# A change to a kernel

A Trainium2 kernel in raw Bass. Each change is traced through the code before it is run; then its result is given, and at the end why.

## The inputs

From the reference program:

~~~python
kernel_name = 'mk_prb_d1_jaxref_r8_197b30'
_drawn_inputs = setup_inputs
def setup_inputs(seed: int=0):
    np.random.seed(seed)
    _w = jnp.asarray
    def _L0_attn_setup():
        import jax, jax.numpy as jnp
        import numpy as np
        import math
        HIDDEN = 128
        HEADS = 16
        HEAD_DIM = HIDDEN // HEADS
        key = jax.random.key(seed)
        ks = jax.random.split(key, 7)
        B, S = (2, 256)
        scale = 1.0 / math.sqrt(HIDDEN)
        return {'x': jax.random.normal(ks[0], (B, S, HIDDEN), dtype=jnp.float32), 'Wq': jax.random.normal(ks[1], (HIDDEN, HIDDEN), dtype=jnp.float32) * scale, 'Wk': jax.random.normal(ks[2], (HIDDEN, HIDDEN), dtype=jnp.float32) * scale, 'Wv': jax.random.normal(ks[3], (HIDDEN, HIDDEN), dtype=jnp.float32) * scale, 'Wo': jax.random.normal(ks[4], (HIDDEN, HIDDEN), dtype=jnp.float32) * scale, 'quantum_phase': jax.random.normal(ks[5], (HEADS, HEAD_DIM), dtype=jnp.float32), 'quantum_amplitude': jnp.ones((HEADS, HEAD_DIM), dtype=jnp.float32)}
    _L0_attn_in = _L0_attn_setup()
    def _L0_ffn_setup():
        import jax, jax.numpy as jnp
        import numpy as np
        TOP_K = 2
        key = jax.random.key(seed)
        k1, k2, k3, k4 = jax.random.split(key, 4)
        B, S, H, F, E = (2, 256, 128, 352, 8)
        hidden_states = jax.random.normal(k1, (B, S, H), dtype=jnp.float32)
        wqkv = jax.random.normal(k2, (3 * E, H), dtype=jnp.float32) * 0.02
        w1 = jax.random.normal(k3, (E, 2 * F, H), dtype=jnp.float32) * 0.02
        w2 = jax.random.normal(k4, (E, H, F), dtype=jnp.float32) * 0.02
        return {'hidden_states': hidden_states, 'wqkv': wqkv, 'w1': w1, 'w2': w2}
    _L0_ffn_in = _L0_ffn_setup()
    _d = {'L0_attn_x': _L0_attn_in['x'], 'L0_attn_Wq': _L0_attn_in['Wq'], 'L0_attn_Wk': _L0_attn_in['Wk'], 'L0_attn_Wv': _L0_attn_in['Wv'], 'L0_attn_Wo': _L0_attn_in['Wo'], 'L0_attn_quantum_phase': _L0_attn_in['quantum_phase'], 'L0_attn_quantum_amplitude': _L0_attn_in['quantum_amplitude'], 'L0_ffn_wqkv': _L0_ffn_in['wqkv'], 'L0_ffn_w1': _L0_ffn_in['w1'], 'L0_ffn_w2': _L0_ffn_in['w2']}
    _x0 = _d['L0_attn_x']
    _d['L0_attn_x'] = jax.random.normal(jax.random.fold_in(jax.random.key(seed), 1), (1, 2048, 128), dtype=_x0.dtype)
    del _x0
    return _d
def setup_inputs(seed=0):
    import zlib
    import numpy as np
    out = dict(_drawn_inputs(seed))
    spreads = {'L0_attn_quantum_amplitude': (1.0, 0.6)}
    factors = {'L0_attn_Wq': 3.564,
     'L0_attn_Wk': 3.18,
     'L0_attn_quantum_phase': 3.175,
     'L0_ffn_wqkv': 8.0,
     'L0_ffn_w1': 8.0,
     'L0_ffn_w2': 8.0}
    for name, (base, spread) in spreads.items():
        noise = np.random.default_rng([zlib.crc32(name.encode()), seed]).standard_normal(out[name].shape)
        drawn = base * np.exp(spread * noise) if base else spread * noise
        out[name] = jnp.asarray(drawn.astype(out[name].dtype))
    for name, factor in factors.items():
        out[name] = (out[name] * factor).astype(out[name].dtype)
    return out
~~~

## The kernel

This version passes the check below. Parts that the changes do not touch are left out, as marked.

~~~python
from contextlib import ExitStack
import numpy as np
import concourse.bass as bass
from concourse import mybir
F32 = mybir.dt.float32
BF16 = mybir.dt.bfloat16
ALU = mybir.AluOpType
ACT = mybir.ActivationFunctionType
AX = mybir.AxisListType.X
P = 128
S = 2048
DM = 128
H = 16
D = 8
E = 8
F = 352
NT = S // P
CW = 512
NC = S // CW
FCH = [(0, 128), (128, 128), (256, 96)]
NF = len(FCH)
ROWS = 2 * D
KQ = 6 * ROWS
KS = KQ + 2
STEPS = NT
CREDIT = 2
TURNED = 1
ADDED = NC
ISQ8 = float(1.0 / np.sqrt(D))
TWO_PI = 2.0 * np.pi
PI_A = 6.28125
PI_B = float(np.float32(2.0 ** -20 * np.floor((TWO_PI - PI_A) * 2.0 ** 20)))
PI_C = float(TWO_PI - PI_A - PI_B)
ROUND = 12582912.0
PI_DOWN = 3.1415925
LOWEST = -3.0e38
EPS = 1e-5
SCORE_BANKS, O_BANK, T_BANK, M_BANK = 0, 4, 5, 6
LEAD = 12
def build(nc, x, Wq, Wk, Wv, Wo, phase, amp, wqkv, w1, w2, ident_in, desc_in, cs_in, out):
    scratch = nc.dram_tensor("qk_parts", [2, 3, H, ROWS, S], BF16, kind="Internal").ap()
    x_v = x.rearrange("a (t p) d -> p (a t) d", p=P)
    out_v = out.rearrange("a (t p) d -> p (a t) d", p=P)
    with ExitStack() as ctx:
        def sb(name, shape, dt):
            return ctx.enter_context(nc.sbuf_tensor(name, shape, dt))
        def sem(name):
            return ctx.enter_context(nc.semaphore(name))
        acc = sb("acc", [P, NT, DM], F32)
        xnT = sb("xnT", [P, S + 1], F32)
        big = sb("big", [P, 4, S], F32)
        rotated = [big[:, i, :] for i in range(4)]
        xn = big[:, 3, :].rearrange("p (t d) -> p t d", d=DM)
        probs = big[:, 0:2, :].rearrange("p a (b c n) -> p a b c n", b=2, c=2)
        attn = big[:, 2, :].rearrange("p (t d) -> p t d", d=DM)
        parts = sb("parts", [P, 4, 3, S], BF16)
        cs = sb("cs", [P, S], F32)
        ident = sb("ident", [P, P], F32)
        desc = sb("desc", [P, E], F32)
        wmat = sb("wmat", [P, 4, DM], F32)
        wo_mod = sb("wo_mod", [P, DM], F32)
        wqkv_sb = sb("wqkv_sb", [3 * E, DM], F32)
        wqkvT = sb("wqkvT", [P, 3 * E], F32)
        stats = sb("stats", [P, NT, 6], F32)
        mv = sb("mv", [P, NT, 2], F32)
        ve = sb("ve", [P, 4, NT], F32)
# ... lines 67 to 84 left out
        m4 = sb("m4", [P, NT, NC], F32)
# ... lines 86 to 92 left out
        ps = ctx.enter_context(nc.psum_tensor("ps", [P, 8, CW], F32))
        x_in = [sem(f"x_in{i}") for i in range(4)]
        ident_ld, const_ld, wmat_ld, phase_ld, cs_ld = (sem(n) for n in ("ident_ld", "const_ld", "wmat_ld", "phase_ld", "cs_ld"))
        w_ld = [sem(f"w_ld{i}") for i in range(2)]
        dve_step, var_ready, sd_ready, xn_ready = (sem(n) for n in ("dve_step", "var_ready", "sd_ready", "xn_ready"))
        xt_ps, xt_ready, wrap_ready = (sem(n) for n in ("xt_ps", "xt_ready", "wrap_ready"))
        ang_ready, sin_ready, mod_ready = (sem(n) for n in ("ang_ready", "sin_ready", "mod_ready"))
        wqkv_ps, wqkv_ready, mix_ps, mix_ready = (sem(n) for n in ("wqkv_ps", "wqkv_ready", "mix_ps", "mix_ready"))
        gexp_in, gexp_out, pw_ready = (sem(n) for n in ("gexp_in", "gexp_out", "pw_ready"))
        proj_ps, rot_ready, v_ps, v_ready, ones_ready = (sem(n) for n in ("proj_ps", "rot_ready", "v_ps", "v_ready", "ones_ready"))
        split_step, parts_ready, scratch_wr = (sem(n) for n in ("split_step", "parts_ready", "scratch_wr"))
        tr_ready, wT_ready = sem("tr_ready"), sem("wT_ready")
        a_ready, g_ready, silu_ready, hid_ready, y_ready, y_added = (
            sem(n) for n in ("a_ready", "g_ready", "silu_ready", "hid_ready", "y_ready", "y_added"))
        aug_ld, score_ready, exp_done, pv_done, vh_ready = (
            sem(n) for n in ("aug_ld", "score_ready", "exp_done", "pv_done", "vh_ready"))
        m_ready, m_reduced, mx_ready, mxT_ready, shift_hi, shift_ready, shift_ld = (
            sem(n) for n in ("m_ready", "m_reduced", "mx_ready", "mxT_ready", "shift_hi", "shift_ready", "shift_ld"))
        o_copied, ot_ready, half_ready, sum_ready, rden_ready, attn_ready = (
            sem(n) for n in ("o_copied", "ot_ready", "half_ready", "sum_ready", "rden_ready", "attn_ready"))
        at_ps, at_ready, fin_ps, fin_ready, out_wr, wo_ready = (
            sem(n) for n in ("at_ps", "at_ready", "fin_ps", "fin_ready", "out_wr", "wo_ready"))
        block = ctx.enter_context(nc.Block())
        def head_steps():
            first = [(0, s) for s in range(3)]
            def body(h0, last):
                steps = [(h0, 0, s) for s in range(3, STEPS)] + [(h0 + 1, 1, s) for s in range(STEPS)]
                return steps if last else steps + [(h0 + 2, 0, s) for s in range(3)]
            return [(h, 0, s) for h, s in first], body
        first_steps, pair_steps = head_steps()
        def run_steps(eng, step):
            for h, par, s in first_steps:
                step(h, par, s, True, False)
            with eng.Fori(0, H // 2 - 1) as pr:
                for h, par, s in pair_steps(pr * 2, False):
                    step(h, par, s, False, False)
            for h, par, s in pair_steps(H - 2, True):
                step(h, par, s, False, h == H - 1)
        @block.sync
        def _(sp):
            for i in range(4):
                sp.dma_start(acc[:, 4 * i:4 * i + 4, :], x_v[:, 4 * i:4 * i + 4, :]).then_inc(x_in[i], 16)
            sp.dma_start(ident[:], ident_in).then_inc(ident_ld, 16)
            sp.dma_start(desc[:], desc_in).then_inc(const_ld, 16)
            sp.dma_start(wqkv_sb[:], wqkv).then_inc(const_ld, 16)
            for i, w in enumerate((Wq, Wk, Wv, Wo)):
                sp.dma_start(wmat[:, i, :], w).then_inc(wmat_ld, 16)
            for src, at in ((phase, 0), (amp, 1)):
                for g in range(2):
                    for half in range(2):
                        sp.dma_start(ang[64 * half:64 * half + 64, at, g:g + 1],
                                     src[8 * g:8 * g + 8, :].rearrange("h (d o) -> (h d) o", o=1)).then_inc(phase_ld, 16)
                sp.dma_start(ang[:, at, 2:3], src.rearrange("h (d o) -> (h d) o", o=1)).then_inc(phase_ld, 16)
            def load_expert(e, par):
                for b in range(2):
                    sp.dma_start(w1raw[:, par, NF * b:NF * b + 2, :],
                                 w1[e, F * b:F * b + 256, :].rearrange("(c p) h -> p c h", p=P)).then_inc(w_ld[par], 16)
                    sp.dma_start(w1raw[0:96, par, NF * b + 2, :], w1[e, F * b + 256:F * b + F, :]).then_inc(w_ld[par], 16)
                sp.dma_start(w2raw[:, par, :], w2[e]).then_inc(w_ld[par], 16)
            load_expert(0, 0)
            load_expert(1, 1)
            sp.dma_start(cs[:], cs_in).then_inc(cs_ld, 16)
            with sp.Fori(0, E // 2 - 1) as pr:
                for par in range(2):
# ... lines 157 to 167 left out
            def load_head(h, par):
                q_parts, k_parts = (0, 0, 0, 1, 1, 2), (0, 1, 2, 0, 1, 0)
                for buf, which, order in ((qa[par], 0, q_parts), (ka[par], 1, k_parts)):
                    for b, part in enumerate(order):
                        sp.dma_start(buf[ROWS * b:ROWS * b + ROWS, :], scratch[which, part, h, :, :]).then_inc(aug_ld, 16)
            def load_shift(h, par, half):
                sp.wait_ge(shift_ready, h * 2 + half + 1)
                for r in range(2):
                    sp.dma_start(qa[par][KQ + r:KQ + r + 1, 1024 * half:1024 * half + 1024].rearrange("o (t p) -> o t p", p=P),
                                 shift[:, r, :]).then_inc(shift_ld, 16)
            load_head(0, 0)
            load_shift(0, 0, 0)
            def step(h, par, s, first, last):
                if s == 0 and not last:
                    sp.wait_ge(score_ready, h * (2 * STEPS))
                    load_head(h + 1, 1 - par)
                if s == 5:
                    load_shift(h, par, 1)
                if s == 13 and not last:
                    load_shift(h + 1, 1 - par, 0)
            run_steps(sp, step)
            for q in range(4):
                sp.wait_ge(fin_ready, q + 1)
                sp.dma_start(out_v[:, 4 * q:4 * q + 4, :], acc[:, 4 * q:4 * q + 4, :]).then_inc(out_wr, 16)
            sp.wait_ge(out_wr, 4 * 16)
        @block.gpsimd
        def _(pool):
            nc.gpsimd.memset(vaug[:], 1.0).then_inc(ones_ready, 1)
            nc.gpsimd.memset(vh[:], 0.0).then_inc(ones_ready, 1)
            done = 0
            for i in range(4):
                pool.wait_ge(rot_ready, 4 * (i + 1))
                for part in range(3):
                    nc.gpsimd.tensor_copy(parts[:, i, part, :], rotated[i]).then_inc(split_step if part < 2 else parts_ready, 1)
                    if part < 2:
                        done += 1
                        pool.wait_ge(split_step, done)
                        nc.gpsimd.tensor_tensor(rotated[i], rotated[i], parts[:, i, part, :], ALU.subtract).then_inc(split_step, 1)
                        done += 1
                        pool.wait_ge(split_step, done)
            def head_values(h, par):
                nc.gpsimd.tensor_copy(vh[:, par, :, 0:D + 1], vaug[:, bass.ds(h, 1), :, :].rearrange("p o t d -> p (o t) d")).then_inc(vh_ready, 1)
            pool.wait_ge(v_ready, 4)
            pool.wait_ge(ones_ready, 4)
            head_values(0, 0)
            def step(h, par, s, first, last):
                if s == 1 and not last:
                    pool.wait_ge(pv_done, h * STEPS + CREDIT)
                    head_values(h + 1, 1 - par)
            run_steps(pool, step)
        @block.scalar
        def _(act):
            act.sem_inc(wT_ready, CREDIT)
            act.sem_inc(silu_ready, CREDIT)
            act.sem_inc(exp_done, CREDIT)
            act.wait_ge(var_ready, 1)
            nc.scalar.activation(ve[:, 1, :], ve[:, 0, :], ACT.Sqrt).then_inc(sd_ready, 1)
            act.wait_ge(ang_ready, 1)
            nc.scalar.activation(ang[:, 5, :], ang[:, 4, :], ACT.Sin, scale=0.5).then_inc(sin_ready, 1)
            act.wait_ge(wqkv_ps, 1)
            nc.scalar.copy(wqkvT[:], ps[:, 2, 0:3 * E]).then_inc(wqkv_ready, 1)
            for c in range(NC):
                act.wait_ge(xt_ps, c + 1)
                nc.scalar.copy(xnT[:, CW * c:CW * c + CW], ps[:, c % 2, :]).then_inc(xt_ready, 1)
            act.wait_ge(xt_ready, 1)
            nc.scalar.copy(xnT[:, S:S + 1], xnT[:, 0:1]).then_inc(wrap_ready, 1)
            act.wait_ge(ones_ready, 4)
            for q in range(4):
                act.wait_ge(v_ps, q + 1)
                nc.scalar.copy(vaug[:, :, 4 * q:4 * q + 4, 0:D],
                               ps[:, 6 + q % 2, :].rearrange("p (t h d) -> p h t d", t=4, h=H)).then_inc(v_ready, 1)
            def expert_weights(e, par):
                for b in range(NF):
                    act.wait_ge(tr_ready, e * NF + b + 1)
                    bank = 6 + (NF * par + b) % 2
                    if b < 2:
                        nc.scalar.copy(w1T[:, par, F * b:F * b + F], ps[:, bank, 0:F]).then_inc(wT_ready, 1)
                    else:
                        nc.scalar.copy(w2T[:, par, 0:2, :], ps[:, bank, 0:2 * DM].rearrange("p (c h) -> p c h", h=DM))
                        nc.scalar.copy(w2T[0:96, par, 2, :], ps[0:96, bank, 2 * DM:3 * DM]).then_inc(wT_ready, 1)
            expert_weights(0, 0)
            for r in range(2):
                act.wait_ge(gexp_in, r + 1)
                if r == 0:
                    nc.scalar.activation(pair[:], pair[:], ACT.Exp).then_inc(gexp_out, 1)
                else:
                    nc.scalar.activation(top[:, 5, :], top[:, 4, :], ACT.Exp).then_inc(gexp_out, 1)
            def expert(e, par, last):
                for k in range(NC * NF):
                    f = k % NF
                    n = e * (NC * NF) + k
                    rows = FCH[f][1]
                    act.wait_ge(a_ready, n + 1)
                    act.wait_ge(hid_ready, n - 1 + CREDIT)
                    nc.scalar.activation(silu[0:rows, k % 2, :], ps[0:rows, k % 2, :], ACT.Silu).then_inc(silu_ready, 1)
                if not last:
                    expert_weights(e + 1, 1 - par)
# ... lines 265 to 269 left out
            def copy_out(unit, steps_done):
                act.wait_ge(pv_done, steps_done + CREDIT)
                act.wait_ge(ot_ready, unit + TURNED)
                nc.scalar.copy(osb[:], ps[:, O_BANK, :]).then_inc(o_copied, 1)
            def step(h, par, s, first, last):
                g = h * STEPS + s
                for b in range(2):
                    act.wait_ge(score_ready, g * 2 + b + 1)
                    act.wait_ge(pv_done, g - 1 + CREDIT)
                    nc.scalar.activation(probs[:, s % 2, b, :, :], ps[:, 2 * b:2 * b + 2, :], ACT.Exp, scale=ISQ8).then_inc(exp_done, 1)
                if s == 0 and not first:
                    copy_out(h * 2 - 1, g)
                if s == 8:
                    copy_out(h * 2, g)
            run_steps(act, step)
            copy_out(2 * H - 1, H * STEPS)
            for q in range(4):
                act.wait_ge(at_ps, q + 1)
                nc.scalar.copy(attnT[:, CW * q:CW * q + CW], ps[:, q, :]).then_inc(at_ready, 1)
        @block.vector
        def _(dve):
            chain = [0]
            def then(ins):
                chain[0] += 1
                ins.then_inc(dve_step, 1)
                dve.wait_ge(dve_step, chain[0])
            dve.sem_inc(m_reduced, CREDIT)
            dve.sem_inc(sum_ready, TURNED)
            dve.sem_inc(attn_ready, TURNED)
            dve.sem_inc(hid_ready, CREDIT)
            dve.sem_inc(y_added, ADDED)
            for i in range(2):
                nc.vector.memset(ka[i][KQ:KS, :], 1.0).then_inc(ones_ready, 1)
            for t in range(NT):
                if t % 4 == 0:
                    dve.wait_ge(x_in[t // 4], 16)
                ins = nc.vector.bn_stats(stats[:, t, :], acc[:, t, :])
            then(ins)
            for t in range(NT):
                ins = nc.vector.bn_aggr(mv[:, t, :], stats[:, t, :])
            then(ins)
            nc.vector.tensor_scalar(ve[:, 0, :], mv[:, :, 1], EPS, None, ALU.add).then_inc(var_ready, 1)
            dve.wait_ge(sd_ready, 1)
            then(nc.vector.reciprocal(rstd[:], ve[:, 1, :]))
# ... lines 314 to 333 left out
            def over_j(ap):
                return ap.unsqueeze(3).to_broadcast([P, NT, E, E])
            def over_e(ap):
                return ap.unsqueeze(2).to_broadcast([P, NT, E, E])
            def by_token(ap):
                return ap.unsqueeze(2).to_broadcast([P, NT, E])
# ... lines 340 to 344 left out
            dve.wait_ge(gexp_out, 1)
            then(nc.vector.tensor_reduce(gate[:, 1, :, :], pair[:], AX, ALU.add))
            then(nc.vector.tensor_tensor(pair[:], pair[:], over_e(mix[:, :, 2 * E:3 * E]), ALU.mult))
            then(nc.vector.tensor_reduce(gate[:, 2, :, :], pair[:], AX, ALU.add))
            then(nc.vector.reciprocal(gate[:, 3, :, :], gate[:, 1, :, :]))
            then(nc.vector.tensor_tensor(gate[:, 4, :, :], gate[:, 2, :, :], gate[:, 3, :, :], ALU.mult))
            dve.wait_ge(const_ld, 2 * 16)
            order = desc[:].unsqueeze(1).to_broadcast([P, NT, E])
            for r, (logits, mask) in enumerate(((4, 5), (6, 7))):
                then(nc.vector.tensor_reduce(top[:, r, :], gate[:, logits, :, :], AX, ALU.max))
                then(nc.vector.tensor_tensor(gate[:, 0, :, :], gate[:, logits, :, :], by_token(top[:, r, :]), ALU.is_equal))
                then(nc.vector.tensor_tensor(gate[:, 1, :, :], gate[:, 0, :, :], order, ALU.mult))
                then(nc.vector.tensor_reduce(top[:, 2 + r, :], gate[:, 1, :, :], AX, ALU.max))
# ... lines 358 to 374 left out
            def add_output(e, c):
                n = e * NC + c
                dve.wait_ge(y_ready, n + 1 + CREDIT)
                dve.wait_ge(y_added, n - NC + 1 + ADDED)
                for k in range(4):
                    t = 4 * c + k
                    ins = nc.vector.scalar_tensor_tensor(acc[:, t, :], ps[:, 4 + c % 2, DM * k:DM * k + DM],
                                                         pw[:, bass.ds(e, 1), t:t + 1].rearrange("p o t -> p (o t)"),
                                                         acc[:, t, :], ALU.mult, ALU.add)
                ins.then_inc(y_added, 1)
            def expert(e):
                for c in range(NC):
                    for f in range(NF):
                        n = e * (NC * NF) + c * NF + f
                        k = c * NF + f
                        rows = FCH[f][1]
                        dve.wait_ge(silu_ready, n + 1 + CREDIT)
                        dve.wait_ge(g_ready, n + 1)
                        if f == 0:
                            dve.wait_ge(y_ready, e * NC + c - 1 + CREDIT)
                        nc.vector.tensor_tensor(hid[0:rows, c % 2, f, :], silu[0:rows, k % 2, :], ps[0:rows, 2 + k % 2, :],
                                                ALU.mult).then_inc(hid_ready, 1)
                        if f == 1 and c > 0:
                            add_output(e, c - 1)
                add_output(e, NC - 1)
            with dve.Fori(0, E // 2) as pr:
                for par in range(2):
                    expert(pr * 2 + par)
            def tile_max(h, i):
                for c in range(NC):
                    m = (h * NT + i) * NC + c
                    dve.wait_ge(m_ready, m + 1)
                    nc.vector.tensor_reduce(m4[:, i, c:c + 1], ps[:, M_BANK + c % 2, :], AX, ALU.max).then_inc(m_reduced, 1)
            def half_max(h, half):
                dve.wait_ge(m_reduced, (h * NT + 8 * half + 8) * NC + CREDIT)
                nc.vector.tensor_reduce(mx[:, half, :], m4[:, 8 * half:8 * half + 8, :], AX, ALU.max).then_inc(mx_ready, 1)
            def make_shift(h, half):
                n = h * 2 + half
                dve.wait_ge(mxT_ready, n + 1)
                dve.wait_ge(shift_ld, n * 32)
                nc.vector.tensor_scalar(shift[:, 0, :], ps[0:8, T_BANK, 0:P], -1.0, None, ALU.mult).then_inc(shift_hi, 1)
                dve.wait_ge(shift_hi, n + 1)
                nc.vector.scalar_tensor_tensor(shift[:, 1, :], ps[0:8, T_BANK, 0:P], -1.0, shift[:, 0, :],
                                               ALU.mult, ALU.subtract).then_inc(shift_ready, 1)
            def normalise(h, u):
                unit = h * 2 + u
                turned = ps[:, T_BANK, :].rearrange("p (b g d) -> p b g d", b=4, g=4)
                dve.wait_ge(ot_ready, unit + 1 + TURNED)
                dve.wait_ge(attn_ready, unit + TURNED)
                nc.vector.tensor_copy(half_sum[:], turned[:, :, 2:4, 0:D + 1]).then_inc(half_ready, 1)
                dve.wait_ge(half_ready, unit + 1)
                nc.vector.tensor_tensor(sums[:], turned[:, :, 0:2, 0:D + 1], half_sum[:], ALU.add).then_inc(sum_ready, 1)
                dve.wait_ge(sum_ready, unit + 1 + TURNED)
                nc.vector.reciprocal(rden[:], sums[:, :, :, D:D + 1]).then_inc(rden_ready, 1)
                dve.wait_ge(rden_ready, unit + 1)
                nc.vector.tensor_tensor(attn[:, 8 * u:8 * u + 8, bass.ds(h * D, D)].rearrange("p (c b) d -> p b c d", c=2),
                                        sums[:, :, :, 0:D], rden[:].to_broadcast([P, 4, 2, D]), ALU.mult).then_inc(attn_ready, 1)
            for i in range(LEAD):
                tile_max(0, i)
                if i == 7:
                    half_max(0, 0)
                if i == 9:
                    make_shift(0, 0)
            def step(h, par, s, first, last):
                if s < 4:
                    tile_max(h, s + LEAD)
                elif not last:
                    tile_max(h + 1, s - 4)
                if s == 3:
                    half_max(h, 1)
                if s == 11 and not last:
                    half_max(h + 1, 0)
                if s == 2 and not first:
                    normalise(h - 1, 1)
                if s == 10:
                    normalise(h, 0)
                if s == 5:
                    make_shift(h, 1)
                if s == 13 and not last:
                    make_shift(h + 1, 0)
            run_steps(dve, step)
            normalise(H - 1, 1)
            for q in range(4):
                dve.wait_ge(fin_ps, q + 1)
                nc.vector.tensor_tensor(acc[:, 4 * q:4 * q + 4, :], acc[:, 4 * q:4 * q + 4, :],
                                        ps[:, 4 + q, :].rearrange("p (t d) -> p t d", t=4), ALU.add).then_inc(fin_ready, 1)
        @block.tensor
        def _(pe):
            pe.sem_inc(y_ready, CREDIT)
            pe.sem_inc(pv_done, CREDIT)
            pe.sem_inc(ot_ready, TURNED)
            pe.wait_ge(ident_ld, 16)
            pe.wait_ge(const_ld, 2 * 16)
            nc.tensor.transpose(ps[:, 2, 0:3 * E], wqkv_sb[:], ident[0:3 * E, 0:3 * E]).then_inc(wqkv_ps, 1)
            for c in range(NC):
                if c >= 2:
                    pe.wait_ge(xt_ready, c - 1)
                for k in range(4):
                    pe.wait_ge(xn_ready, 4 * c + k + 1)
                    ins = nc.tensor.transpose(ps[:, c % 2, P * k:P * k + P], xn[:, 4 * c + k, :], ident[:])
                ins.then_inc(xt_ps, 1)
            pe.wait_ge(wqkv_ready, 1)
            pe.wait_ge(xt_ready, NC)
            for t in range(NT):
                ins = nc.tensor.matmul(ps[:, 3, 3 * E * t:3 * E * t + 3 * E], xnT[:, P * t:P * t + P], wqkvT[:], start=True, stop=True)
# ... lines 480 to 490 left out
            def expert_weights(e, par):
                pe.wait_ge(w_ld[par], (e - par) * 40 + 80)
                for b in range(NF):
                    bank = 6 + (NF * par + b) % 2
                    pe.wait_ge(wT_ready, e * NF + b - 1 + CREDIT)
                    for f, (f0, n) in enumerate(FCH):
                        if b < 2:
                            ins = nc.tensor.transpose(ps[:, bank, f0:f0 + n], w1raw[0:n, par, NF * b + f, :], ident[0:n, 0:n])
                        else:
                            ins = nc.tensor.transpose(ps[0:n, bank, DM * f:DM * f + DM], w2raw[:, par, f0:f0 + n], ident[:])
                    ins.then_inc(tr_ready, 1)
# ... lines 502 to 513 left out
            def expert_out(e, par, c):
                n = e * NC + c
                pe.wait_ge(hid_ready, n * NF + NF + CREDIT)
                pe.wait_ge(y_added, n - 1 + ADDED)
                for k in range(4):
                    for f, (f0, rows) in enumerate(FCH):
                        ins = nc.tensor.matmul(ps[:, 4 + c % 2, DM * k:DM * k + DM], hid[0:rows, c % 2, f, P * k:P * k + P],
                                               w2T[0:rows, par, f, :], start=f == 0, stop=f == NF - 1)
                ins.then_inc(y_ready, 1)
            def expert(e, par, last):
                pe.wait_ge(wT_ready, e * NF + NF + CREDIT)
                for c in range(NC):
                    for f, (f0, rows) in enumerate(FCH):
                        k = c * NF + f
                        n = e * (NC * NF) + k
                        pe.wait_ge(silu_ready, n - 1 + CREDIT)
                        pe.wait_ge(hid_ready, n - 1 + CREDIT)
                        for b, ready in ((0, a_ready), (1, g_ready)):
                            nc.tensor.matmul(ps[0:rows, 2 * b + k % 2, :], w1T[:, par, F * b + f0:F * b + f0 + rows],
                                             xnT[:, CW * c:CW * c + CW], start=True, stop=True).then_inc(ready, 1)
                        if f == 0 and c > 0:
                            expert_out(e, par, c - 1)
                if not last:
                    expert_weights(e + 1, 1 - par)
                expert_out(e, par, NC - 1)
            with pe.Fori(0, E // 2 - 1) as pr:
                for par in range(2):
                    expert(pr * 2 + par, par, False)
            expert(E - 2, 0, False)
            expert(E - 1, 1, True)
            pe.wait_ge(hid_ready, E * NC * NF + CREDIT)
            pe.wait_ge(y_added, E * NC + ADDED)
            def scores(h, par, s):
                g = h * STEPS + s
                u, k = s // 8, s % 8
                if k == 0:
                    pe.wait_ge(shift_ld, (h * 2 + u + 1) * 32)
                for b in range(2):
                    t = 2 * k + b
                    pe.wait_ge(exp_done, g * 2 + b - 1 + CREDIT)
                    for c in range(2):
                        col = CW * (2 * u + c)
                        ins = nc.tensor.matmul(ps[:, SCORE_BANKS + 2 * b + c, :], ka[par][:, P * t:P * t + P],
                                               qa[par][:, col:col + CW], start=True, stop=True)
                    ins.then_inc(score_ready, 1)
                    yield
            def max_scores(h, par, i):
                for c in range(NC):
                    m = (h * NT + i) * NC + c
                    pe.wait_ge(m_reduced, m - 1 + CREDIT)
                    nc.tensor.matmul(ps[:, M_BANK + c % 2, :], qa[par][0:KQ, P * i:P * i + P],
                                     ka[par][0:KQ, CW * c:CW * c + CW], start=True, stop=True).then_inc(m_ready, 1)
                    yield
            def weighted_values(h, par, s):
                g = h * STEPS + s
                u, k = s // 8, s % 8
                if s == 0:
                    pe.wait_ge(vh_ready, h + 1)
                if k == 0:
                    pe.wait_ge(o_copied, h * 2 + u)
                pe.wait_ge(exp_done, g * 2 + 2 + CREDIT)
                for b in range(2):
                    for c in range(2):
                        col = 32 * (2 * b + c)
                        ins = nc.tensor.matmul(ps[col:col + 32, O_BANK, :], vh[:, par, 2 * k + b, :], probs[:, s % 2, b, c, :],
                                               start=k == 0, stop=k == 7, tile_position=(0, col))
                ins.then_inc(pv_done, 1)
            def turn_max(h, half):
                pe.wait_ge(mx_ready, h * 2 + half + 1)
                if not (isinstance(h, int) and h == 0 and half == 0):
                    pe.wait_ge(sum_ready, h * 2 + half - 1 + TURNED)
                nc.tensor.transpose(ps[0:8, T_BANK, 0:P], mx[:, half, :], ident[:]).then_inc(mxT_ready, 1)
            def turn_out(h, u):
                unit = h * 2 + u
                pe.wait_ge(o_copied, unit + 1)
                pe.wait_ge(shift_ready, unit + 1)
                pe.wait_ge(sum_ready, unit + TURNED)
                for b in range(4):
                    ins = nc.tensor.transpose(ps[:, T_BANK, P * b:P * b + P], osb[:, P * b:P * b + P], ident[:])
                ins.then_inc(ot_ready, 1)
            def all_of(gen):
                for _ in gen:
                    pass
            pe.wait_ge(aug_ld, 12 * 16)
            pe.wait_ge(ones_ready, 4)
            for i in range(LEAD):
                all_of(max_scores(0, 0, i))
                if i == 8:
                    turn_max(0, 0)
            def step(h, par, s, first, last):
                if s == 4 and not last:
                    pe.wait_ge(aug_ld, h * 192 + 384)
                sc = scores(h, par, s)
                ms = max_scores(h, par, s + LEAD) if s < 4 else iter(()) if last else max_scores(h + 1, 1 - par, s - 4)
                next(sc)
                next(ms, None)
                next(sc)
                next(ms, None)
                if s > 0:
                    weighted_values(h, par, s - 1)
                elif not first:
                    weighted_values(h - 1, 1 - par, STEPS - 1)
                all_of(sc)
                all_of(ms)
                if s == 2 and not first:
                    turn_out(h - 1, 1)
                if s == 10:
                    turn_out(h, 0)
                if s == 5:
                    turn_max(h, 1)
                if s == 13 and not last:
                    turn_max(h + 1, 0)
            run_steps(pe, step)
            weighted_values(H - 1, 1, STEPS - 1)
            turn_out(H - 1, 1)
            pe.wait_ge(attn_ready, 2 * H + TURNED)
            pe.wait_ge(wo_ready, 1)
            for q in range(4):
                for k in range(4):
# ... lines 633 to 640 left out
_INS = ["L0_attn_x", "L0_attn_Wq", "L0_attn_Wk", "L0_attn_Wv", "L0_attn_Wo", "L0_attn_quantum_phase",
        "L0_attn_quantum_amplitude", "L0_ffn_wqkv", "L0_ffn_w1", "L0_ffn_w2"]
def kernel(**inputs):
    import concourse.bacc as _bacc
    from concourse.bass_utils import run_bass_kernel_spmd as _run
    angle = 2.0 * np.pi * np.arange(S, dtype=np.float64) / S
    rows = np.stack([np.cos(angle), np.sin(angle)]).astype(np.float32)
    shape_constants = {
        "identity": np.eye(P, dtype=np.float32),
        "descending": np.tile(np.arange(E, 0, -1, dtype=np.float32), (P, 1)),
        "cos_sin": np.repeat(rows, P // 2, axis=0),
    }
    nc = _bacc.Bacc("TRN2", target_bir_lowering=False, num_devices=1)
    arrays, args = {}, []
    for name in _INS:
        arrays[f"in_{name}"] = np.ascontiguousarray(inputs[name])
    arrays.update(shape_constants)
    for name, a in arrays.items():
        args.append(nc.dram_tensor(name, a.shape, mybir.dt.from_np(a.dtype), kind="ExternalInput").ap())
    out = nc.dram_tensor("out", (1, S, DM), F32, kind="ExternalOutput").ap()
# ... lines 661 to 664 left out
~~~

## The check

Each version is built for the chip and then run in the instruction-level simulator with its race detector on. The run must end, and the outputs must be finite and agree with the reference within bounds. A version can fail by a data race, a semaphore race, a deadlock, NaN or inf, wrong values, a read of memory that it has not written, or a refusal by the build. The simulator fills memory that was never written with NaN and refuses most reads of bytes that still belong to an earlier tile.

## Change 1, to the kernel above

~~~diff
--- before.py
+++ after.py
@@ -36,8 +36,11 @@
 LOWEST = -3.0e38
 EPS = 1e-5
 SCORE_BANKS, O_BANK, T_BANK, M_BANK = 0, 4, 5, 6
+SPAN, BELOW = 130.0, 62.0
+SQ8 = float(np.sqrt(D))
+SLACK = 1.02
 LEAD = 12
-def build(nc, x, Wq, Wk, Wv, Wo, phase, amp, wqkv, w1, w2, ident_in, desc_in, cs_in, out):
+def build(nc, x, Wq, Wk, Wv, Wo, phase, amp, wqkv, w1, w2, ident_in, desc_in, cs_in, sel_in, out):
     scratch = nc.dram_tensor("qk_parts", [2, 3, H, ROWS, S], BF16, kind="Internal").ap()
     x_v = x.rearrange("a (t p) d -> p (a t) d", p=P)
     out_v = out.rearrange("a (t p) d -> p (a t) d", p=P)
@@ -57,6 +60,17 @@
         cs = sb("cs", [P, S], F32)
         ident = sb("ident", [P, P], F32)
         desc = sb("desc", [P, E], F32)
+        sel = sb("sel", [P, 8], F32)
+        sel16 = sb("sel16", [P, 3, 8], BF16)
+        squares = [big[:, i, 0:S // 2].bitcast(BF16) for i in range(4)]
+        kmean = sb("kmean", [P, 2], F32)
+        ones = sb("ones", [P, P], F32)
+        knorm = sb("knorm", [P, 2, H], F32)
+        kdiag = sb("kdiag", [H, 2, H], F32)
+        bound = sb("bound", [P, 3, NT, H], F32)
+        use_max = sb("use_max", [P, H], F32)
+        flags = sb("flags", [1, H], mybir.dt.int32)
+        other = sb("other", [P, H, NT], F32)
         wmat = sb("wmat", [P, 4, DM], F32)
         wo_mod = sb("wo_mod", [P, DM], F32)
         wqkv_sb = sb("wqkv_sb", [3 * E, DM], F32)
@@ -99,8 +113,11 @@
         ang_ready, sin_ready, mod_ready = (sem(n) for n in ("ang_ready", "sin_ready", "mod_ready"))
         wqkv_ps, wqkv_ready, mix_ps, mix_ready = (sem(n) for n in ("wqkv_ps", "wqkv_ready", "mix_ps", "mix_ready"))
         gexp_in, gexp_out, pw_ready = (sem(n) for n in ("gexp_in", "gexp_out", "pw_ready"))
+        norm_parts, kmean_ready = sem("norm_parts"), sem("kmean_ready")
         proj_ps, rot_ready, v_ps, v_ready, ones_ready = (sem(n) for n in ("proj_ps", "rot_ready", "v_ps", "v_ready", "ones_ready"))
         split_step, parts_ready, scratch_wr = (sem(n) for n in ("split_step", "parts_ready", "scratch_wr"))
+        norms_ps, kmax_in, kmaxT_ps, kdiag_ready, kmax_ps, use_ready, use_ps, flags_ready = (
+            sem(n) for n in ("norms_ps", "kmax_in", "kmaxT_ps", "kdiag_ready", "kmax_ps", "use_ready", "use_ps", "flags_ready"))
         tr_ready, wT_ready = sem("tr_ready"), sem("wT_ready")
         a_ready, g_ready, silu_ready, hid_ready, y_ready, y_added = (
             sem(n) for n in ("a_ready", "g_ready", "silu_ready", "hid_ready", "y_ready", "y_added"))
@@ -113,27 +130,31 @@
         at_ps, at_ready, fin_ps, fin_ready, out_wr, wo_ready = (
             sem(n) for n in ("at_ps", "at_ready", "fin_ps", "fin_ready", "out_wr", "wo_ready"))
         block = ctx.enter_context(nc.Block())
-        def head_steps():
-            first = [(0, s) for s in range(3)]
-            def body(h0, last):
-                steps = [(h0, 0, s) for s in range(3, STEPS)] + [(h0 + 1, 1, s) for s in range(STEPS)]
-                return steps if last else steps + [(h0 + 2, 0, s) for s in range(3)]
-            return [(h, 0, s) for h, s in first], body
-        first_steps, pair_steps = head_steps()
+        def part_a(h, par):
+            return [(h, par, t) for t in range(NT - LEAD)]
+        def part_b(h, par):
+            return [(h, par, t) for t in range(NT - LEAD, STEPS)]
+        def run_heads(eng, run):
+            run("a", part_a(0, 0), True, False)
+            with eng.Fori(0, H // 2 - 1) as pr:
+                for par in range(2):
+                    run("b", part_b(pr * 2 + par, par), False, False)
+                    run("a", part_a(pr * 2 + par + 1, 1 - par), False, False)
+            run("b", part_b(H - 2, 0), False, False)
+            run("a", part_a(H - 1, 1), False, True)
+            run("b", part_b(H - 1, 1), False, True)
         def run_steps(eng, step):
-            for h, par, s in first_steps:
-                step(h, par, s, True, False)
-            with eng.Fori(0, H // 2 - 1) as pr:
-                for h, par, s in pair_steps(pr * 2, False):
-                    step(h, par, s, False, False)
-            for h, par, s in pair_steps(H - 2, True):
-                step(h, par, s, False, h == H - 1)
+            def run(part, steps, first, last):
+                for h, par, t in steps:
+                    step(h, par, t, first, last)
+            run_heads(eng, run)
         @block.sync
         def _(sp):
             for i in range(4):
                 sp.dma_start(acc[:, 4 * i:4 * i + 4, :], x_v[:, 4 * i:4 * i + 4, :]).then_inc(x_in[i], 16)
             sp.dma_start(ident[:], ident_in).then_inc(ident_ld, 16)
             sp.dma_start(desc[:], desc_in).then_inc(const_ld, 16)
+            sp.dma_start(sel[:], sel_in).then_inc(const_ld, 16)
             sp.dma_start(wqkv_sb[:], wqkv).then_inc(const_ld, 16)
             for i, w in enumerate((Wq, Wk, Wv, Wo)):
                 sp.dma_start(wmat[:, i, :], w).then_inc(wmat_ld, 16)
@@ -194,21 +215,27 @@
         def _(pool):
             nc.gpsimd.memset(vaug[:], 1.0).then_inc(ones_ready, 1)
             nc.gpsimd.memset(vh[:], 0.0).then_inc(ones_ready, 1)
+            pool.wait_ge(const_ld, 3 * 16)
+            nc.gpsimd.tensor_copy(sel16[:, 0, :], sel[:]).then_inc(norm_parts, 1)
             done = 0
             for i in range(4):
                 pool.wait_ge(rot_ready, 4 * (i + 1))
                 for part in range(3):
                     nc.gpsimd.tensor_copy(parts[:, i, part, :], rotated[i]).then_inc(split_step if part < 2 else parts_ready, 1)
+                    if part == 2:
+                        pool.wait_ge(parts_ready, i + 1)
                     if part < 2:
                         done += 1
                         pool.wait_ge(split_step, done)
                         nc.gpsimd.tensor_tensor(rotated[i], rotated[i], parts[:, i, part, :], ALU.subtract).then_inc(split_step, 1)
                         done += 1
                         pool.wait_ge(split_step, done)
+                hi = parts[:, i, 0, :]
+                nc.gpsimd.tensor_tensor(squares[i], hi, hi, ALU.mult).then_inc(norm_parts, 1)
             def head_values(h, par):
                 nc.gpsimd.tensor_copy(vh[:, par, :, 0:D + 1], vaug[:, bass.ds(h, 1), :, :].rearrange("p o t d -> p (o t) d")).then_inc(vh_ready, 1)
             pool.wait_ge(v_ready, 4)
-            pool.wait_ge(ones_ready, 4)
+            pool.wait_ge(ones_ready, 5)
             head_values(0, 0)
             def step(h, par, s, first, last):
                 if s == 1 and not last:
@@ -231,7 +258,7 @@
                 nc.scalar.copy(xnT[:, CW * c:CW * c + CW], ps[:, c % 2, :]).then_inc(xt_ready, 1)
             act.wait_ge(xt_ready, 1)
             nc.scalar.copy(xnT[:, S:S + 1], xnT[:, 0:1]).then_inc(wrap_ready, 1)
-            act.wait_ge(ones_ready, 4)
+            act.wait_ge(ones_ready, 5)
             for q in range(4):
                 act.wait_ge(v_ps, q + 1)
                 nc.scalar.copy(vaug[:, :, 4 * q:4 * q + 4, 0:D],
@@ -298,6 +325,7 @@
             dve.sem_inc(attn_ready, TURNED)
             dve.sem_inc(hid_ready, CREDIT)
             dve.sem_inc(y_added, ADDED)
+            nc.vector.memset(ones[:], 1.0).then_inc(ones_ready, 1)
             for i in range(2):
                 nc.vector.memset(ka[i][KQ:KS, :], 1.0).then_inc(ones_ready, 1)
             for t in range(NT):
@@ -348,7 +376,7 @@
             then(nc.vector.tensor_reduce(gate[:, 2, :, :], pair[:], AX, ALU.add))
             then(nc.vector.reciprocal(gate[:, 3, :, :], gate[:, 1, :, :]))
             then(nc.vector.tensor_tensor(gate[:, 4, :, :], gate[:, 2, :, :], gate[:, 3, :, :], ALU.mult))
-            dve.wait_ge(const_ld, 2 * 16)
+            dve.wait_ge(const_ld, 3 * 16)
             order = desc[:].unsqueeze(1).to_broadcast([P, NT, E])
             for r, (logits, mask) in enumerate(((4, 5), (6, 7))):
                 then(nc.vector.tensor_reduce(top[:, r, :], gate[:, logits, :, :], AX, ALU.max))
@@ -397,9 +425,33 @@
                         if f == 1 and c > 0:
                             add_output(e, c - 1)
                 add_output(e, NC - 1)
-            with dve.Fori(0, E // 2) as pr:
+            with dve.Fori(0, E // 2 - 1) as pr:
                 for par in range(2):
                     expert(pr * 2 + par)
+            dve.wait_ge(norm_parts, 5)
+            for g in range(2):
+                then(nc.vector.tensor_reduce(kmean[:, g:g + 1], parts[:, 2 * g + 1, 0, :], AX, ALU.add))
+                nc.vector.tensor_scalar(sel16[:, 1 + g, :], sel[:], kmean[:, g:g + 1], 1.0 / S, ALU.mult, ALU.mult).then_inc(kmean_ready, 1)
+            dve.wait_ge(norms_ps, 1)
+            q_norm = ps[:, 7, 0:NT * H].rearrange("p (t h) -> p t h", t=NT)
+            k_norm = ps[:, 7, NT * H:2 * NT * H].rearrange("p (t h) -> p h t", t=NT)
+            mean = ps[:, 6, 0:NT * H].rearrange("p (t h) -> p t h", t=NT)
+            nc.vector.tensor_reduce(knorm[:, 0, :], k_norm, AX, ALU.max).then_inc(kmax_in, 1)
+            dve.wait_ge(kmaxT_ps, 1)
+            then(nc.vector.tensor_reduce(kdiag[:, 1, 0:1], ps[0:H, 6, 256:256 + P], AX, ALU.max))
+            nc.vector.tensor_scalar(kdiag[:, 0, :], ident[0:H, 0:H], kdiag[:, 1, 0:1], SLACK * SLACK, ALU.mult, ALU.mult).then_inc(kdiag_ready, 1)
+            then(nc.vector.tensor_scalar(bound[:, 0, :, :], mean, SPAN * SQ8, 0.0, ALU.add, ALU.max))
+            then(nc.vector.tensor_tensor(bound[:, 1, :, :], bound[:, 0, :, :], bound[:, 0, :, :], ALU.mult))
+            dve.wait_ge(kmax_ps, 1)
+            then(nc.vector.tensor_copy(knorm[:, 1, :], ps[:, 6, 384:384 + H]))
+            then(nc.vector.tensor_tensor(bound[:, 2, :, :], q_norm, knorm[:, 1, :].unsqueeze(1).to_broadcast([P, NT, H]), ALU.mult))
+            then(nc.vector.tensor_tensor(bound[:, 0, :, :], bound[:, 2, :, :], bound[:, 1, :, :], ALU.is_gt))
+            nc.vector.tensor_reduce(use_max[:], bound[:, 0, :, :].rearrange("p t h -> p h t"), AX, ALU.max).then_inc(use_ready, 1)
+            then(nc.vector.tensor_scalar(other[:].rearrange("p h t -> p t h"), mean, BELOW * SQ8, None, ALU.add))
+            dve.wait_ge(use_ps, 1)
+            nc.vector.tensor_copy(flags[:], ps[0:1, 6, 400:400 + H]).then_inc(flags_ready, 1)
+            for e in range(E - 2, E):
+                expert(e)
             def tile_max(h, i):
                 for c in range(NC):
                     m = (h * NT + i) * NC + c
@@ -429,16 +481,24 @@
                 dve.wait_ge(rden_ready, unit + 1)
                 nc.vector.tensor_tensor(attn[:, 8 * u:8 * u + 8, bass.ds(h * D, D)].rearrange("p (c b) d -> p b c d", c=2),
                                         sums[:, :, :, 0:D], rden[:].to_broadcast([P, 4, 2, D]), ALU.mult).then_inc(attn_ready, 1)
-            for i in range(LEAD):
-                tile_max(0, i)
-                if i == 7:
-                    half_max(0, 0)
-                if i == 9:
-                    make_shift(0, 0)
-            def step(h, par, s, first, last):
-                if s < 4:
+            def no_max(h, i0, n):
+                if not (isinstance(h, int) and h == 0):
+                    dve.wait_ge(mx_ready, h * 2)
+                nc.vector.tensor_copy(m4[:, i0:i0 + n, :], other[:, bass.ds(h, 1), i0:i0 + n].rearrange("p o t -> p (o t)")
+                                      .unsqueeze(2).to_broadcast([P, n, NC])).then_inc(m_reduced, n * NC)
+            dve.wait_ge(flags_ready, 1)
+            need = dve.value_load(flags[0:1, 0:1], min_val=0, max_val=P)
+            with dve.If(need != 0):
+                for i in range(LEAD):
+                    tile_max(0, i)
+            with dve.Else():
+                no_max(0, 0, LEAD)
+            half_max(0, 0)
+            make_shift(0, 0)
+            def step(h, par, s, first, last, with_max):
+                if with_max and s < 4:
                     tile_max(h, s + LEAD)
-                elif not last:
+                elif with_max:
                     tile_max(h + 1, s - 4)
                 if s == 3:
                     half_max(h, 1)
@@ -452,7 +512,26 @@
                     make_shift(h, 1)
                 if s == 13 and not last:
                     make_shift(h + 1, 0)
-            run_steps(dve, step)
+            flag = [need]
+            def run(part, steps, first, last):
+                h = steps[0][0]
+                if part == "b" and not last:
+                    flag[0] = dve.value_load(flags[0:1, bass.ds(h + 1, 1)], min_val=0, max_val=P)
+                if part == "b" and last:
+                    for h, par, t in steps:
+                        step(h, par, t, first, last, False)
+                    return
+                with dve.If(flag[0] != 0):
+                    for h, par, t in steps:
+                        step(h, par, t, first, last, True)
+                with dve.Else():
+                    if part == "a":
+                        no_max(h, LEAD, NT - LEAD)
+                    else:
+                        no_max(h + 1, 0, LEAD)
+                    for h, par, t in steps:
+                        step(h, par, t, first, last, False)
+            run_heads(dve, run)
             normalise(H - 1, 1)
             for q in range(4):
                 dve.wait_ge(fin_ps, q + 1)
@@ -464,7 +543,7 @@
             pe.sem_inc(pv_done, CREDIT)
             pe.sem_inc(ot_ready, TURNED)
             pe.wait_ge(ident_ld, 16)
-            pe.wait_ge(const_ld, 2 * 16)
+            pe.wait_ge(const_ld, 3 * 16)
             nc.tensor.transpose(ps[:, 2, 0:3 * E], wqkv_sb[:], ident[0:3 * E, 0:3 * E]).then_inc(wqkv_ps, 1)
             for c in range(NC):
                 if c >= 2:
@@ -539,11 +618,29 @@
             with pe.Fori(0, E // 2 - 1) as pr:
                 for par in range(2):
                     expert(pr * 2 + par, par, False)
+            pe.wait_ge(wT_ready, (E - 1) * NF + CREDIT)
+            pe.wait_ge(norm_parts, 5)
+            pe.wait_ge(kmean_ready, 2)
+            for t in range(NT):
+                for i in range(4):
+                    at = (i % 2) * NT * H + t * H + (i // 2) * 8
+                    nc.tensor.matmul(ps[:, 7, at:at + 8], squares[i][:, P * t:P * t + P], sel16[:, 0, :], start=True, stop=True)
+                for g in range(2):
+                    at = t * H + g * 8
+                    ins = nc.tensor.matmul(ps[:, 6, at:at + 8], parts[:, 2 * g, 0, P * t:P * t + P], sel16[:, 1 + g, :], start=True, stop=True)
+            ins.then_inc(norms_ps, 1)
+            pe.wait_ge(kmax_in, 1)
+            nc.tensor.transpose(ps[0:H, 6, 256:256 + P], knorm[:, 0, :], ident[:]).then_inc(kmaxT_ps, 1)
+            pe.wait_ge(kdiag_ready, 1)
+            nc.tensor.matmul(ps[:, 6, 384:384 + H], ones[0:H, :], kdiag[:, 0, :], start=True, stop=True).then_inc(kmax_ps, 1)
+            pe.wait_ge(use_ready, 1)
+            nc.tensor.matmul(ps[0:1, 6, 400:400 + H], ones[:, 0:1], use_max[:], start=True, stop=True).then_inc(use_ps, 1)
+            pe.wait_ge(flags_ready, 1)
             expert(E - 2, 0, False)
             expert(E - 1, 1, True)
             pe.wait_ge(hid_ready, E * NC * NF + CREDIT)
             pe.wait_ge(y_added, E * NC + ADDED)
-            def scores(h, par, s):
+            def scores(h, par, s, skipped):
                 g = h * STEPS + s
                 u, k = s // 8, s % 8
                 if k == 0:
@@ -555,6 +652,8 @@
                         col = CW * (2 * u + c)
                         ins = nc.tensor.matmul(ps[:, SCORE_BANKS + 2 * b + c, :], ka[par][:, P * t:P * t + P],
                                                qa[par][:, col:col + CW], start=True, stop=True)
+                        if skipped and b == 0 and c == 0:
+                            ins.then_inc(m_ready, skipped)
                     ins.then_inc(score_ready, 1)
                     yield
             def max_scores(h, par, i):
@@ -595,16 +694,21 @@
                 for _ in gen:
                     pass
             pe.wait_ge(aug_ld, 12 * 16)
-            pe.wait_ge(ones_ready, 4)
-            for i in range(LEAD):
-                all_of(max_scores(0, 0, i))
-                if i == 8:
-                    turn_max(0, 0)
-            def step(h, par, s, first, last):
+            pe.wait_ge(ones_ready, 5)
+            need = pe.value_load(flags[0:1, 0:1], min_val=0, max_val=P)
+            with pe.If(need != 0):
+                for i in range(LEAD):
+                    all_of(max_scores(0, 0, i))
+            with pe.Else():
+                pe.sem_inc(m_ready, LEAD * NC)
+            turn_max(0, 0)
+            def step(h, par, s, first, last, with_max, skipped=0):
                 if s == 4 and not last:
                     pe.wait_ge(aug_ld, h * 192 + 384)
-                sc = scores(h, par, s)
-                ms = max_scores(h, par, s + LEAD) if s < 4 else iter(()) if last else max_scores(h + 1, 1 - par, s - 4)
+                sc = scores(h, par, s, skipped)
+                ms = iter(())
+                if with_max:
+                    ms = max_scores(h, par, s + LEAD) if s < 4 else max_scores(h + 1, 1 - par, s - 4)
                 next(sc)
                 next(ms, None)
                 next(sc)
@@ -623,7 +727,22 @@
                     turn_max(h, 1)
                 if s == 13 and not last:
                     turn_max(h + 1, 0)
-            run_steps(pe, step)
+            flag = [need]
+            def run(part, steps, first, last):
+                h = steps[0][0]
+                if part == "b" and not last:
+                    flag[0] = pe.value_load(flags[0:1, bass.ds(h + 1, 1)], min_val=0, max_val=P)
+                if part == "b" and last:
+                    for h, par, t in steps:
+                        step(h, par, t, first, last, False)
+                    return
+                with pe.If(flag[0] != 0):
+                    for h, par, t in steps:
+                        step(h, par, t, first, last, True)
+                with pe.Else():
+                    for n, (h, par, t) in enumerate(steps):
+                        step(h, par, t, first, last, False, len(steps) * NC if n == 0 else 0)
+            run_heads(pe, run)
             weighted_values(H - 1, 1, STEPS - 1)
             turn_out(H - 1, 1)
             pe.wait_ge(attn_ready, 2 * H + TURNED)
@@ -649,6 +768,7 @@
         "identity": np.eye(P, dtype=np.float32),
         "descending": np.tile(np.arange(E, 0, -1, dtype=np.float32), (P, 1)),
         "cos_sin": np.repeat(rows, P // 2, axis=0),
+        "head_of_row": np.tile(np.repeat(np.eye(8, dtype=np.float32), D, axis=0), (2, 1)),
     }
     nc = _bacc.Bacc("TRN2", target_bir_lowering=False, num_devices=1)
     arrays, args = {}, []
~~~

### Trace

1. The diff in order.
- Constants SPAN, BELOW, SQ8, SLACK, and a `sel_in` input.
- New SBUF: `sel`, `sel16`, `kmean`, `ones`, `knorm`, `kdiag`, `bound`, `use_max`, `flags`, `other`. `squares` are bf16 views over `big[:, i, 0:1024]`.
- Semaphores `norm_parts`, `kmean_ready`, and `norms_ps` through `flags_ready`.
- Steps are regrouped as part a (s 0..3) and part b (s 4..15).
- `const_ld` total rises to 48 and `ones_ready` to 5.
- Pool adds `sel16[:, 0]`, a `parts_ready` wait and the squares.
- DVE splits the expert loop at 6 and adds a bound computation on PSUM banks 6 and 7. `no_max` and If/Else follow.
- PE adds norm matmuls into banks 6 and 7, a skip branch and `m_ready` bulk increments.
- Host adds `head_of_row`.

2. Counts. `const_ld` is raised by desc, sel and wqkv, which is 48; pool, DVE and PE wait for `3 * 16`. `ones_ready` is raised by `vaug`, `vh`, `ones` and two `ka` memsets, which is 5; all three printed waits ask for 5. `norm_parts` is 1 + 4 = 5. These agree.

3. Step regrouping. Order is a(0); for pr = 0, b(0), a(1), b(1), a(2); for the last trip pr = 6, b(12), a(13), b(13), a(14); then b(14), a(15), b(15). Parities are 0,1,1,0 in a trip and match h mod 2. `last` is true for h = 15 only. The flag loaded in b(h) is flags[h+1], and a(h+1) reuses it; a(0) uses `need`. The largest index is 15. Correct.

4. Does `squares[i]` overwrite `rotated[i]` too early? The third part copy reads `rotated[i]`, and `pool.wait_ge(parts_ready, i + 1)` stands before the multiply, so the read has completed. Later writers of `big` are `probs` and `attn`. Both depend on PE score or output matmuls that follow the norm matmuls in PE order. MATMULs complete in program order, so this closes.

5. Skip accounting. With max, part a gives 4 tiles × 4 = 16 and part b 12 × 4 = 48 increments of `m_ready`. Skipped, the first score matmul adds `len(steps) * NC`, which is 16 or 48, and the lead adds 48. For `m_reduced`, `no_max` adds 4·4 or 12·4. For h = 1, `half_max(1, 0)` wants (16 + 8)·4 + 2 = 98. After head 0 (64) and `no_max(1, 0, 12)` (48), plus credit 2, the value is 114. `half_max(1, 1)` wants 130, and 114 + 16 = 130. At h = 15 the final value is 1024 + 2. No wait starves here.

6. Can `no_max` overwrite `m4` while a maximum reads it? `no_max(h+1, 0, 12)` waits `mx_ready >= 2h + 2`, raised by `half_max(h, 1)` at s = 3 of part a. `no_max(h, 12, 4)` waits 2h, which covers `half_max(h-1, 1)`. Head 0 has no earlier reader. The accesses are ordered.

7. Mixed branches on banks 6 and 7. A first max matmul with index m waits `m - 1 + CREDIT`. If the previous part was skipped, that value comes from the `no_max` copy, issued after every earlier `tile_max` on the FIFO DVE. The bank is free.

8. Entry to the norm section. ACT copies bank 6 and 7 transposes for expert 6. The PE waits `(E - 1) * NF + CREDIT` = 21 + 2, which is all copies through expert 6. Bank 7 receives columns 0..511 completely (16 tiles × 16, twice) and bank 6 columns 0..255, so `q_norm`, `k_norm` and `mean` are fully written. The bf16 operands match. `knorm[:, 0]` transposes from [128,16] to [16,128]; `ones[0:H, :]` with `kdiag[:, 0, :]` gives [128,16]. `ones` was set at the start of the DVE queue, before `kdiag_ready`. Shapes and definitions hold.

9. Bank 6 inside that section, both queues side by side.
DVE: reads `ps[0:H, 6, 256:256 + P]`, then writes `kdiag` with `.then_inc(kdiag_ready, 1)`. Next it issues `then(nc.vector.tensor_scalar(bound[:, 0, :, :], mean, ...))`, where `mean = ps[:, 6, 0:NT * H]`. Only after two operations does it reach `dve.wait_ge(kmax_ps, 1)`.
PE: `pe.wait_ge(kdiag_ready, 1)` and then a matmul into `ps[:, 6, 384:384 + H]`.
Question: does anything order the `mean` read with that matmul? The PE was released by the instruction before the read, and the DVE waits for the matmul only after the read. `then` waits only on `dve_step`, which the PE never looks at. So they are unordered. Bytes are disjoint (0..1023 against 1536..1599), but the bank and all four quadrants are shared. The Trainium skill's page on PSUM says a TensorE write and a VectorE read on one bank and quadrant collide even at different addresses, and asks for guards by bank. Both start just after `kdiag_ready`, and the read covers 256 elements per partition, so overlap in time is likely.

10. The same shape repeats. `use_max` raises `use_ready`; the DVE next reads `mean` for `other`, and only then waits `use_ps`. The PE, released by `use_ready`, writes `ps[0:1, 6, 400:400 + H]`. Quadrant 0 of bank 6 is shared again, unordered. The remaining pairs are guarded: the transpose into bank 6 follows `kmax_in`, whose DVE reader used bank 7 and then waits `kmaxT_ps`. The 384 copy waits `kmax_ps`, and the next PE write to the bank waits `use_ready`.

11. Leaving the section. The PE waits `flags_ready` before expert 6, so `expert_weights(7, 1)` cannot touch banks 7 and 6 under a DVE read. The value loads on both engines follow `flags_ready`. Flags are integers 0..128 within `max_val=P`.

12. Values. The skipped shift is mean + 62·√8 in raw score units. The test keeps the largest score within 130·√8 of the mean, so scaled exponents reach at most about 68, and the sum has a term near exp(−62) or more. Both fit fp32. A 1.02 squared slack covers rounding of the high parts.

13. Deadlock. In the skip branch the PE still waits `aug_ld` at s = 4 and `mx_ready` in `turn_max`; DVE `half_max` at s = 3 and 11 precedes each. `turn_max(0, 0)` now follows the lead, as does `half_max(0, 0)`. No cycle is seen. SBUF growth is a few KiB; the total cannot be formed because allocations are left out.

14. Weighing. Counts, branches, numerics and reuse hold. The first fault met is the `mean` read of bank 6 beside the PE matmul released by `kdiag_ready`; the `other` read beside the `use_max` matmul comes second. Both are bank conflicts with disjoint bytes, so the doubt is only whether the detector judges by bank. The forecast is a data race through a PSUM bank conflict.

Verdict before the run: it fails with a data race (chance of passing: 29 in 100).

### Result

The version failed with a data race.

~~~text
PsumBankConflict: PSUM bank conflict (core 0): PE WRITE(ps) and the earlier DVE READ(ps) both use PSUM bank 6, partitions 0-31, and nothing orders them: the earlier instruction is DVE instruction #286 and engine PE is only synchronized with DVE instructions through #285.
Prior Instruction I-2060 : DVE TensorScalarPtr out=[dt.float32@bound_set:[[768, 128], [1, 256]]] in=[dt.float32@ps_set+3072:[[4096, 128], [1, 256]], 367.6955262170047, 0] op0=AluOpType.add reverse0=False op1=AluOpType.max reverse1=False apply_transpose=False is_tensor_scalar_addr=False is_scalar_tensor_tensor=False is_tensor_tensor_scan=False negate_second_output=False  update:S[dve_step]++1
Current Instruction I-4304 :  PE Matmult wait:S[kdiag_ready]>=1 out=[dt.float32@ps_set+3456:[[4096, 128], [1, 16]]] in=[dt.float32@kdiag_set:[[32, 16], [1, 16]], dt.float32@ones_set:[[128, 16], [1, 128]]] start_tensor_calc=True stop_tensor_calc=True tile_size=(32, 128) tile_position=(0, 0)  update:S[kmax_ps]++1
~~~

## Trying a fix

Step 9 names it: I-2060, DVE #286, is the read of `mean`; I-4304 waits only for `kdiag_ready`, raised by #285. The read must precede that increment. Step 10's `other` read must likewise precede `use_ready`, so both pairs of lines are swapped.

~~~diff
--- before.py
+++ after.py
@@ -440,6 +440,6 @@
             dve.wait_ge(kmaxT_ps, 1)
             then(nc.vector.tensor_reduce(kdiag[:, 1, 0:1], ps[0:H, 6, 256:256 + P], AX, ALU.max))
+            then(nc.vector.tensor_scalar(bound[:, 0, :, :], mean, SPAN * SQ8, 0.0, ALU.add, ALU.max))
             nc.vector.tensor_scalar(kdiag[:, 0, :], ident[0:H, 0:H], kdiag[:, 1, 0:1], SLACK * SLACK, ALU.mult, ALU.mult).then_inc(kdiag_ready, 1)
-            then(nc.vector.tensor_scalar(bound[:, 0, :, :], mean, SPAN * SQ8, 0.0, ALU.add, ALU.max))
             then(nc.vector.tensor_tensor(bound[:, 1, :, :], bound[:, 0, :, :], bound[:, 0, :, :], ALU.mult))
             dve.wait_ge(kmax_ps, 1)
@@ -447,6 +447,6 @@
             then(nc.vector.tensor_tensor(bound[:, 2, :, :], q_norm, knorm[:, 1, :].unsqueeze(1).to_broadcast([P, NT, H]), ALU.mult))
             then(nc.vector.tensor_tensor(bound[:, 0, :, :], bound[:, 2, :, :], bound[:, 1, :, :], ALU.is_gt))
+            then(nc.vector.tensor_scalar(other[:].rearrange("p h t -> p t h"), mean, BELOW * SQ8, None, ALU.add))
             nc.vector.tensor_reduce(use_max[:], bound[:, 0, :, :].rearrange("p t h -> p h t"), AX, ALU.max).then_inc(use_ready, 1)
-            then(nc.vector.tensor_scalar(other[:].rearrange("p h t -> p t h"), mean, BELOW * SQ8, None, ALU.add))
             dve.wait_ge(use_ps, 1)
             nc.vector.tensor_copy(flags[:], ps[0:1, 6, 400:400 + H]).then_inc(flags_ready, 1)
~~~

Each `mean` read now completes, through the `dve_step` wait in `then`, before the increment that releases the next PE write to bank 6. Each also follows the wait for the previous PE write, `kmaxT_ps` or `kmax_ps`. No count or allocation changes, and the PE waits for nothing new, so no cycle arises. The remaining risk is a fault hidden later, in the branches, the bulk `m_ready` increments or the numerics of skipped maxima. The counts in the trace speak against one. Chance of passing: 78 in 100.

The patched version passed the check.

The run confirms that the conflict is gone and that the branches taken, counts and values pass the check; the patched version was not run on a chip. The patch cures the fault. It gives up the overlap of the two `mean` reads with the PE writes that followed their release, and keeps the whole change. The `other` read could also stand before the `kdiag_ready` increment. No run tested the first swap alone, so the need of the second is not proven by a run.

## Why change 1 failed

The deciding rule is that PSUM must be guarded by bank and quadrant, not by address; the Trainium skill's PSUM page states it. A chip would be exposed too: that page reports a hardware error and mostly wrong read data when such accesses overlap. Before the change these reads and writes did not exist, and the max matmuls and maxima on the same bank were kept apart by `m_ready` and `m_reduced`.

The trace in hindsight. The forecast was right, and step 9 decided it. The result settles the doubt left in step 14: the detector judges by bank and partition group, not by bytes. The message does not reach the second pair, named in step 10, so that one is likely by the same rule, and the patched version does not have it. The SBUF space in step 13 rested on left-out allocations; the simulator reached this section, so the build accepted them.

To carry over. When one engine raises a semaphore that releases another engine's access to a PSUM bank, check whether the first engine's next instructions, up to its own wait for that access, still read or write the same bank in a shared quadrant, whatever the columns. Each such access must complete before the release, or be ordered with the other engine's access by another wait.
